# A change to a kernel

A Trainium2 kernel in raw Bass. Each change is traced through the code before it is run; then its result is given, and at the end why.

## The inputs

From the reference program:

~~~python
kernel_name = 'mk_conv_seq_d1_conv_nhwc64_d2a6d4'
_drawn_inputs = setup_inputs
def setup_inputs(seed: int = 0):
    np.random.seed(seed)
    _w = jnp.asarray
    def _rec_inputs():
        import jax
        import jax.numpy as jnp
        _gk = jax.random.key(seed)
        x = -7.109e-05 + 0.9999 * jax.random.normal(jax.random.fold_in(_gk, 1), (64, 128, 128, 64), jnp.float32)
        return x
    x = _rec_inputs()
    def _L0_conv_setup():
        import jax, jax.numpy as jnp
        import numpy as np
        B, H, W, C = (64, 128, 128, 64)
        BN_EPS = 0.001
        key = jax.random.key(seed)
        ks = jax.random.split(key, 12)
        u = lambda k, shape: jax.random.uniform(k, shape, jnp.float32, -0.05, 0.05)
        return {'x': jax.random.normal(ks[0], (B, H, W, C), jnp.float32), 'gamma': jnp.ones((C,), jnp.float32), 'beta': jnp.zeros((C,), jnp.float32), 'moving_mean': jax.random.normal(ks[1], (C,), jnp.float32) * 0.1, 'moving_var': jnp.ones((C,), jnp.float32) + jax.random.uniform(ks[2], (C,), jnp.float32) * 0.1, 'Wq': u(ks[3], (C, C)), 'bq': jnp.zeros((C,), jnp.float32), 'Wk': u(ks[4], (C, C)), 'bk': jnp.zeros((C,), jnp.float32), 'Wv': u(ks[5], (C, C)), 'bv': jnp.zeros((C,), jnp.float32), 'Wo': u(ks[6], (C, C)), 'bo': jnp.zeros((C,), jnp.float32)}
    _L0_conv_all = _L0_conv_setup()
    _L0_conv_in = {k: v for k, v in _L0_conv_all.items() if k in ('gamma', 'beta', 'moving_mean', 'moving_var', 'Wq', 'bq', 'Wk', 'bk', 'Wv', 'bv', 'Wo', 'bo', )}
    del _L0_conv_all
    return {
        "x": x,
        "L0_conv_gamma": _L0_conv_in["gamma"],
        "L0_conv_beta": _L0_conv_in["beta"],
        "L0_conv_moving_mean": _L0_conv_in["moving_mean"],
        "L0_conv_moving_var": _L0_conv_in["moving_var"],
        "L0_conv_Wq": _L0_conv_in["Wq"],
        "L0_conv_bq": _L0_conv_in["bq"],
        "L0_conv_Wk": _L0_conv_in["Wk"],
        "L0_conv_bk": _L0_conv_in["bk"],
        "L0_conv_Wv": _L0_conv_in["Wv"],
        "L0_conv_bv": _L0_conv_in["bv"],
        "L0_conv_Wo": _L0_conv_in["Wo"],
        "L0_conv_bo": _L0_conv_in["bo"],
    }
def setup_inputs(seed=0):
    import zlib
    import numpy as np
    out = dict(_drawn_inputs(seed))
    spreads = {'L0_conv_gamma': (1.0, 0.2),
     'L0_conv_beta': (0.0, 0.1),
     'L0_conv_bq': (0.0, 0.8),
     'L0_conv_bk': (0.0, 0.8),
     'L0_conv_bv': (0.0, 0.348),
     'L0_conv_bo': (0.0, 0.1)}
    factors = {'L0_conv_moving_var': 4.037, 'L0_conv_Wq': 8.0, 'L0_conv_Wk': 8.0, 'L0_conv_Wv': 7.619}
    for name, (base, spread) in spreads.items():
        noise = np.random.default_rng([zlib.crc32(name.encode()), seed]).standard_normal(out[name].shape)
        drawn = base * np.exp(spread * noise) if base else spread * noise
        out[name] = jnp.asarray(drawn.astype(out[name].dtype))
    for name, factor in factors.items():
        out[name] = (out[name] * factor).astype(out[name].dtype)
    return out
~~~

## The kernel

This version passes the check below.

~~~python
from contextlib import ExitStack
import concourse.bass as bass
from concourse import mybir
F32 = mybir.dt.float32
ALU = mybir.AluOpType
ACT = mybir.ActivationFunctionType
AX_X = mybir.AxisListType.X
BN_EPS = 0.001
GROUP = 4
RING = 4
DMA_INC = 16
def build(nc: bass.Bass, x, gamma, beta, mean, var, wq, bq, wk, bk, wv, bv, wo, bo, out):
    B, H, W, C = x.shape
    PAIRS = GROUP // 2
    N = B * H // GROUP
    VW = C + 2
    SCALE = float(C) ** -0.5
    assert W == 128 and 2 * C == 128 and N % RING == 0 and N >= 3 * RING
    x_groups = x.rearrange("b h w c -> (b h) w c").rearrange("(g s) w c -> g w s c", s=GROUP)
    out_groups = out.rearrange("b h w c -> (b h) w c").rearrange("(g s) w c -> g w s c", s=GROUP)
    with ExitStack() as ctx:
        def sb(name, shape):
            return ctx.enter_context(nc.sbuf_tensor(name, shape, F32))
        def psum(name):
            return ctx.enter_context(nc.psum_tensor(name, [128, 512], F32))
        def sem(name):
            return ctx.enter_context(nc.semaphore(name))
        def sem_ring(name):
            return [sem(f"{name}{i}") for i in range(RING)]
        x_in = sb("x_in", [128, RING, GROUP, C])
        xT = sb("xT", [128, 2, PAIRS, W])
        gT = sb("gT", [128, PAIRS, W])
        v_aug = sb("v_aug", [128, RING, GROUP, VW])
        probs = sb("probs", [128, GROUP, W])
        probsT = sb("probsT", [128, GROUP, W])
        row_max = sb("row_max", [128, RING, GROUP])
        top = sb("top", [128, RING, GROUP])
        neg_top = sb("neg_top", [128, RING, GROUP])
        inv_sum = sb("inv_sum", [128, RING, GROUP])
        attn = sb("attn", [128, RING, GROUP, C])
        resid = sb("resid", [128, RING, GROUP, C])
        y = sb("y", [128, RING, GROUP, C])
        ident = sb("ident", [128, 128])
        w_g = sb("w_g", [128, 2, C])
        w_v = sb("w_v", [128, 2, C + 1])
        g_bias = sb("g_bias", [128, 1])
        t_bias = sb("t_bias", [128, 1])
        a_row = sb("a_row", [128, C])
        r_row = sb("r_row", [128, C])
        w_raw = sb("w_raw", [C, 4, C])
        w_fold = sb("w_fold", [C, 3, C])
        w_foldT = sb("w_foldT", [C, 3, 2, C])
        norm_col = sb("norm_col", [C, 4])
        norm_row = sb("norm_row", [128, 5, C])
        bias_col = sb("bias_col", [C, 3])
        bias_fold = sb("bias_fold", [C, 3])
        bias_wide = sb("bias_wide", [C, 2, 128])
        ab_col = sb("ab_col", [C, 2])
        b_row = sb("b_row", [128, C])
        col_tmp = sb("col_tmp", [C, 3])
        row_tmp = sb("row_tmp", [128, 3, C])
        turns_ps, g_ps, v_ps, probsT_ps = (psum(n) for n in ("turns_ps", "g_ps", "v_ps", "probsT_ps"))
        xT_ps = attn_ps = turns_ps
        score_ps = [ctx.enter_context(nc.psum_tensor(f"score_ps{i}", [128, 2, 512], F32)) for i in range(2)]
        x_loaded = sem_ring("x_loaded")
        y_stored = sem_ring("y_stored")
        xT_made = sem_ring("xT_made")
        g_made = sem_ring("g_made")
        v_made = sem_ring("v_made")
        scores_made = sem_ring("scores_made")
        probsT_made = sem_ring("probsT_made")
        attn_made = sem_ring("attn_made")
        xT_kept = sem_ring("xT_kept")
        max_found = sem_ring("max_found")
        top_found = sem_ring("top_found")
        neg_top_found = sem_ring("neg_top_found")
        sum_inverted = sem_ring("sum_inverted")
        attn_kept = sem_ring("attn_kept")
        g_kept = sem_ring("g_kept")
        v_kept = sem_ring("v_kept")
        probs_found = sem_ring("probs_found")
        probsT_kept = sem_ring("probsT_kept")
        x_scaled = sem_ring("x_scaled")
        resid_found = sem_ring("resid_found")
        y_found = sem_ring("y_found")
        params_loaded = sem("params_loaded")
        pool_const = sem("pool_const")
        dve_setup = sem("dve_setup")
        pe_setup = sem("pe_setup")
        act_setup = sem("act_setup")
        COL_VAR, ROW_VAR, FOLDED, TRANSPOSED, BIASED, WIDE, DVE_READY = 1, 2, 15, 16, 17, 18, 28
        PARAM_DMAS = 4 + 4 + 5 + 3
        def uses(r, n):
            return r + (n // RING + 1)
        def parts(n):
            return n % RING
        block = ctx.enter_context(nc.Block())
        def pipeline(eng, step):
            for t in range(-2, RING):
                step(0, t, True)
            with eng.Fori(1, N // RING - 1) as r:
                for t in range(RING):
                    step(r, t, False)
            for t in range(RING + 1):
                step(N // RING - 1, t, True)
        def exists(r, n, peeled):
            return not peeled or 0 <= RING * r + n < N
        @block.sync
        def _(sp):
            for i, w in enumerate((wq, wk, wv, wo)):
                sp.dma_start(w_raw[:, i, :], w).then_inc(params_loaded, DMA_INC)
            for i, v in enumerate((gamma, beta, mean, var)):
                sp.dma_start(norm_col[:, i:i + 1], v.rearrange("(c o) -> c o", o=1)).then_inc(params_loaded, DMA_INC)
            for i, v in enumerate((gamma, beta, mean, var, bo)):
                sp.dma_start(norm_row[:, i, :], v.rearrange("(o c) -> o c", o=1).broadcast_to([128, C])).then_inc(params_loaded, DMA_INC)
            for i, v in enumerate((bq, bk, bv)):
                sp.dma_start(bias_col[:, i:i + 1], v.rearrange("(c o) -> c o", o=1)).then_inc(params_loaded, DMA_INC)
            def load(r, n, peeled):
                if not exists(r, n, peeled):
                    return
                if not (peeled and RING * r + n < RING):
                    sp.wait_ge(xT_made[parts(n)], uses(r, n - RING))
                    sp.wait_ge(resid_found[parts(n)], uses(r, n - RING))
                sp.dma_start(x_in[:, parts(n), :, :], x_groups[r * RING + n]).then_inc(x_loaded[parts(n)], DMA_INC)
            def store(r, n, peeled):
                if not exists(r, n, peeled):
                    return
                sp.wait_ge(y_found[parts(n)], uses(r, n))
                sp.dma_start(out_groups[r * RING + n], y[:, parts(n), :, :]).then_inc(y_stored[parts(n)], DMA_INC)
            for n in range(RING):
                load(0, n, True)
            def step(r, t, peeled):
                if not (peeled and RING * r + t + RING + 2 < RING):
                    load(r, t + RING + 2, peeled)
                store(r, t - 1, peeled)
            for t in range(-2, RING):
                step(0, t, True)
            with sp.Fori(1, N // RING - 2) as r:
                for t in range(RING):
                    step(r, t, False)
            for t in range(RING):
                step(N // RING - 2, t, True)
            for t in range(RING + 1):
                step(N // RING - 1, t, True)
            for s in y_stored:
                sp.wait_ge(s, DMA_INC * (N // RING))
        @block.gpsimd
        def _(pool):
            nc.gpsimd.memset(ident[:], 0.0).then_inc(pool_const, 1)
            nc.gpsimd.memset(w_g[:], 0.0).then_inc(pool_const, 1)
            nc.gpsimd.memset(w_v[:], 0.0).then_inc(pool_const, 1)
            nc.gpsimd.memset(v_aug[:], 1.0).then_inc(pool_const, 1)
            pool.wait_ge(pool_const, 4)
            nc.gpsimd.affine_select(out=ident[:], in_=ident[:], compare_op=ALU.not_equal, fill=1.0, base=0,
                                    pattern=[[-1, 128]], channel_multiplier=1).then_inc(pool_const, 1)
            a_b = a_row[:, None, :].broadcast_to([128, GROUP, C])
            r_b = r_row[:, None, :].broadcast_to([128, GROUP, C])
            pool.wait_ge(dve_setup, DVE_READY)
            def step(r, t, peeled):
                n = t + 2
                if exists(r, n, peeled):
                    s = parts(n)
                    pool.wait_ge(x_loaded[s], DMA_INC * uses(r, n))
                    if not (peeled and RING * r + n < RING):
                        pool.wait_ge(y_found[s], uses(r, n - RING))
                    nc.gpsimd.tensor_tensor(resid[:, s], x_in[:, s], a_b, ALU.mult).then_inc(x_scaled[s], 1)
                    pool.wait_ge(x_scaled[s], uses(r, n))
                    nc.gpsimd.tensor_tensor(resid[:, s], resid[:, s], r_b, ALU.add).then_inc(resid_found[s], 1)
                n = t - 1
                if exists(r, n, peeled):
                    s = parts(n)
                    pool.wait_ge(resid_found[s], uses(r, n))
                    pool.wait_ge(attn_kept[s], uses(r, n))
                    if not (peeled and RING * r + n < RING):
                        pool.wait_ge(y_stored[s], DMA_INC * uses(r, n - RING))
                    nc.gpsimd.tensor_tensor(y[:, s], attn[:, s], resid[:, s], ALU.add).then_inc(y_found[s], 1)
            pipeline(pool, step)
        @block.scalar
        def _(act):
            act.wait_ge(dve_setup, ROW_VAR)
            nc.scalar.activation(col_tmp[:, 1:2], col_tmp[:, 0:1], ACT.Sqrt).then_inc(act_setup, 1)
            nc.scalar.activation(row_tmp[:, 1, :], row_tmp[:, 0, :], ACT.Sqrt).then_inc(act_setup, 1)
            def step(r, t, peeled):
                n = t - 1
                if exists(r, n, peeled):
                    s = parts(n)
                    act.wait_ge(probsT_made[s], uses(r, n))
                    nc.scalar.activation(probsT[:], probsT_ps[:], ACT.Copy).then_inc(probsT_kept[s], 1)
                n = t + 1
                if exists(r, n, peeled):
                    s = parts(n)
                    act.wait_ge(g_made[s], uses(r, n))
                    nc.scalar.activation(gT[:], g_ps[:, 0:PAIRS * W], ACT.Identity,
                                         bias=g_bias[:, 0:1]).then_inc(g_kept[s], 1)
                    act.wait_ge(v_made[s], uses(r, n))
                    nc.scalar.activation(v_aug[:, s, :, 0:C + 1],
                                         v_ps[:, 0:GROUP * (C + 1)].rearrange("p (s c) -> p s c", s=GROUP),
                                         ACT.Copy).then_inc(v_kept[s], 1)
                n = t
                if exists(r, n, peeled):
                    s = parts(n)
                    act.wait_ge(neg_top_found[s], uses(r, n))
                    for q in range(GROUP):
                        last = nc.scalar.activation(probs[:, q, :], score_ps[n % 2][:, q % 2, q // 2 * W:(q // 2 + 1) * W], ACT.Exp,
                                                    bias=neg_top[:, s, q:q + 1])
                    last.then_inc(probs_found[s], 1)
            act.wait_ge(dve_setup, DVE_READY)
            pipeline(act, step)
        @block.vector
        def _(dve):
            done = [0]
            def chain(ins):
                done[0] += 1
                ins.then_inc(dve_setup, 1)
                dve.wait_ge(dve_setup, done[0])
            dve.wait_ge(params_loaded, DMA_INC * PARAM_DMAS)
            chain(nc.vector.tensor_scalar(col_tmp[:, 0:1], norm_col[:, 3:4], BN_EPS, None, ALU.add))
            chain(nc.vector.tensor_scalar(row_tmp[:, 0, :], norm_row[:, 3, :], BN_EPS, None, ALU.add))
            assert done[0] == ROW_VAR
            dve.wait_ge(act_setup, 2)
            chain(nc.vector.reciprocal(col_tmp[:, 2:3], col_tmp[:, 1:2]))
            chain(nc.vector.tensor_tensor(ab_col[:, 0:1], col_tmp[:, 2:3], norm_col[:, 0:1], ALU.mult))
            chain(nc.vector.tensor_tensor(ab_col[:, 1:2], ab_col[:, 0:1], norm_col[:, 2:3], ALU.mult))
            chain(nc.vector.tensor_tensor(ab_col[:, 1:2], norm_col[:, 1:2], ab_col[:, 1:2], ALU.subtract))
            chain(nc.vector.reciprocal(row_tmp[:, 2, :], row_tmp[:, 1, :]))
            chain(nc.vector.tensor_tensor(a_row[:], row_tmp[:, 2, :], norm_row[:, 0, :], ALU.mult))
            chain(nc.vector.tensor_tensor(b_row[:], a_row[:], norm_row[:, 2, :], ALU.mult))
            chain(nc.vector.tensor_tensor(b_row[:], norm_row[:, 1, :], b_row[:], ALU.subtract))
            chain(nc.vector.tensor_tensor(b_row[:], b_row[:], norm_row[:, 4, :], ALU.add))
            chain(nc.vector.tensor_scalar(w_fold[:, 0, :], w_raw[:, 0, :], ab_col[:, 0:1], SCALE, ALU.mult, ALU.mult))
            chain(nc.vector.tensor_scalar(w_fold[:, 1, :], w_raw[:, 1, :], ab_col[:, 0:1], None, ALU.mult))
            chain(nc.vector.tensor_scalar(w_fold[:, 2, :], w_raw[:, 2, :], ab_col[:, 0:1], None, ALU.mult))
            dve.wait_ge(pe_setup, 1)
            chain(nc.vector.tensor_tensor(bias_fold[:], xT_ps[0:C, 0:3], bias_col[:], ALU.add))
            assert done[0] == FOLDED
            dve.wait_ge(pe_setup, 2)
            chain(nc.vector.tensor_copy(w_foldT[:], g_ps[0:C, 0:3 * 2 * C].rearrange("p (k h c) -> p k h c", k=3, h=2)))
            assert done[0] == TRANSPOSED
            chain(nc.vector.tensor_scalar(bias_fold[:, 0:1], bias_fold[:, 0:1], SCALE, None, ALU.mult))
            assert done[0] == BIASED
            chain(nc.vector.tensor_copy(bias_wide[:], bias_fold[:, 0:3:2, None].broadcast_to([C, 2, 128])))
            assert done[0] == WIDE
            dve.wait_ge(pe_setup, 3)
            dve.wait_ge(pool_const, 5)
            for h in range(2):
                p = slice(h * C, (h + 1) * C)
                chain(nc.vector.tensor_copy(w_g[p, h, :], v_ps[p, 0:C]))
                chain(nc.vector.tensor_copy(w_v[p, h, 1:C + 1], v_ps[p, C:2 * C]))
                chain(nc.vector.tensor_copy(w_v[p, h, 0:1], v_ps[p, 2 * C + 1:2 * C + 2]))
            chain(nc.vector.tensor_copy(g_bias[:], v_ps[:, 2 * C:2 * C + 1]))
            chain(nc.vector.tensor_copy(t_bias[:], v_ps[:, 2 * C + 2:2 * C + 3]))
            chain(nc.vector.tensor_tensor(r_row[:], v_ps[:, 3 * C:4 * C], b_row[:], ALU.add))
            chain(nc.vector.tensor_copy(col_tmp[:, 0:1], col_tmp[:, 1:2]))
            assert done[0] == DVE_READY, done[0]
            def step(r, t, peeled):
                n = t
                if exists(r, n, peeled):
                    s = parts(n)
                    dve.wait_ge(scores_made[s], uses(r, n))
                    nc.vector.tensor_reduce(row_max[:, s, :], score_ps[n % 2][:, :, 0:PAIRS * W].rearrange("p h (k w) -> p k h w", k=PAIRS),
                                            AX_X, ALU.max).then_inc(max_found[s], 1)
                    dve.wait_ge(max_found[s], uses(r, n))
                    dve.wait_ge(v_kept[s], uses(r, n))
                    nc.vector.scalar_tensor_tensor(out=top[:, s, :], in0=v_aug[:, s, :, 0], scalar=t_bias[:, 0:1],
                                                   in1=row_max[:, s, :], op0=ALU.add, op1=ALU.add).then_inc(top_found[s], 1)
                    dve.wait_ge(top_found[s], uses(r, n))
                    nc.vector.scalar_tensor_tensor(out=neg_top[:, s, :], in0=v_aug[:, s, :, 0], scalar=t_bias[:, 0:1],
                                                   in1=top[:, s, :], op0=ALU.add, op1=ALU.subtract).then_inc(neg_top_found[s], 1)
                n = t + 2
                if exists(r, n, peeled):
                    s = parts(n)
                    dve.wait_ge(xT_made[s], uses(r, n))
                    nc.vector.tensor_copy(xT[:, n % 2], xT_ps[:, 0:PAIRS * W].rearrange("p (k w) -> p k w", k=PAIRS)) \
                        .then_inc(xT_kept[s], 1)
                n = t - 1
                if exists(r, n, peeled):
                    s = parts(n)
                    dve.wait_ge(attn_made[s], uses(r, n))
                    rows = attn_ps[:, 0:GROUP * (C + 1)].rearrange("p (s c) -> p s c", s=GROUP)
                    nc.vector.reciprocal(inv_sum[:, s, :], rows[:, :, C]).then_inc(sum_inverted[s], 1)
                    dve.wait_ge(sum_inverted[s], uses(r, n))
                    if not (peeled and RING * r + n < RING):
                        dve.wait_ge(y_found[s], uses(r, n - RING))
                    nc.vector.tensor_tensor(attn[:, s], rows[:, :, 0:C],
                                            inv_sum[:, s, :, None].broadcast_to([128, GROUP, C]),
                                            ALU.mult).then_inc(attn_kept[s], 1)
            pipeline(dve, step)
        @block.tensor
        def _(pe):
            pe.wait_ge(dve_setup, FOLDED - 1)
            for i in range(3):
                last = nc.tensor.matmul(xT_ps[0:C, i:i + 1], w_raw[:, i, :], ab_col[:, 1:2], start=True, stop=True)
            last.then_inc(pe_setup, 1)
            pe.wait_ge(pool_const, 5)
            for i in range(3):
                for h in range(2):
                    last = nc.tensor.transpose(g_ps[0:C, (2 * i + h) * C:(2 * i + h + 1) * C], w_fold[:, i, :],
                                               ident[0:C, 0:C])
            last.then_inc(pe_setup, 1)
            pe.wait_ge(dve_setup, WIDE)
            wqT, wkT, wvT = (w_foldT[:, i].rearrange("p h c -> p (h c)") for i in range(3))
            for o, lhsT, rhs in ((0, wqT, w_foldT[:, 1, 0, :]),
                                 (C, wvT, w_raw[:, 3, :]),
                                 (2 * C, wkT, bias_fold[:, 0:1]),
                                 (2 * C + 1, wqT, bias_fold[:, 1:2]),
                                 (2 * C + 2, bias_wide[:, 0, :], bias_fold[:, 1:2]),
                                 (3 * C, bias_wide[:, 1, :], w_raw[:, 3, :])):
                last = nc.tensor.matmul(v_ps[:, o:o + rhs.shape[1]], lhsT, rhs, start=True, stop=True)
            last.then_inc(pe_setup, 1)
            pe.wait_ge(dve_setup, DVE_READY)
            w_g_all = w_g[:].rearrange("p h c -> p (h c)")
            w_v_all = w_v[:].rearrange("p h c -> p (h c)")
            def step(r, t, peeled):
                n = t
                if exists(r, n, peeled):
                    s = parts(n)
                    pe.wait_ge(g_kept[s], uses(r, n))
                    for q in (0, 1, 2, 3):
                        k, h = q // 2, q % 2
                        p = slice(h * C, (h + 1) * C)
                        last = nc.tensor.matmul(score_ps[n % 2][:, h, k * W:(k + 1) * W], gT[p, k, :], xT[p, n % 2, k, :],
                                                start=True, stop=True)
                    last.then_inc(scores_made[s], 1)
                n = t + 2
                if exists(r, n, peeled):
                    s = parts(n)
                    pe.wait_ge(x_loaded[s], DMA_INC * uses(r, n))
                    if not (peeled and RING * r + n < RING):
                        pe.wait_ge(attn_kept[s], uses(r, n - RING))
                    elif RING * r + n > 0:
                        pe.wait_ge(xT_kept[parts(n - 1)], uses(r, n - 1))
                    for k in range(PAIRS):
                        last = nc.tensor.transpose(xT_ps[:, k * W:(k + 1) * W],
                                                   x_in[:, s, 2 * k:2 * k + 2, :].rearrange("p s c -> p (s c)"), ident[:])
                    last.then_inc(xT_made[s], 1)
                n = t - 1
                if exists(r, n, peeled):
                    s = parts(n)
                    pe.wait_ge(probs_found[s], uses(r, n))
                    for q in range(GROUP):
                        last = nc.tensor.transpose(probsT_ps[:, q * W:(q + 1) * W], probs[:, q, :], ident[:])
                    last.then_inc(probsT_made[s], 1)
                n = t + 1
                if exists(r, n, peeled):
                    s = parts(n)
                    pe.wait_ge(xT_kept[s], uses(r, n))
                    nc.tensor.matmul(g_ps[:, 0:PAIRS * W], w_g_all, xT[:, n % 2].rearrange("p k w -> p (k w)"),
                                     start=True, stop=True).then_inc(g_made[s], 1)
                    if not (peeled and RING * r + n < 1):
                        pe.wait_ge(v_kept[parts(n - 1)], uses(r, n - 1))
                    for k in range(PAIRS):
                        last = nc.tensor.matmul(v_ps[:, k * 2 * (C + 1):(k + 1) * 2 * (C + 1)], xT[:, n % 2, k, :], w_v_all,
                                                start=True, stop=True)
                    last.then_inc(v_made[s], 1)
                n = t - 1
                if exists(r, n, peeled):
                    s = parts(n)
                    pe.wait_ge(probsT_kept[s], uses(r, n))
                    if peeled and RING * r + n == N - 1:
                        pe.wait_ge(v_kept[s], uses(r, n))
                    if not (peeled and RING * r + n + 3 >= N):
                        pe.wait_ge(xT_kept[parts(n + 3)], uses(r, n + 3))
                    else:
                        pe.wait_ge(attn_kept[parts(n - 1)], uses(r, n - 1))
                    for q in range(GROUP):
                        last = nc.tensor.matmul(attn_ps[:, q * (C + 1):(q + 1) * (C + 1)], probsT[:, q, :],
                                                v_aug[:, s, q, 1:VW], start=True, stop=True)
                    last.then_inc(attn_made[s], 1)
            pipeline(pe, step)
_PARAMS = ["gamma", "beta", "moving_mean", "moving_var", "Wq", "bq", "Wk", "bk", "Wv", "bv", "Wo", "bo"]
def kernel(**inputs):
    import numpy as np
    import concourse.bacc as bacc
    from concourse.bass_utils import run_bass_kernel_spmd
    nc = bacc.Bacc("TRN2", target_bir_lowering=False, num_devices=1)
    arrays, aps = {}, []
    for name in ["x"] + ["L0_conv_" + p for p in _PARAMS]:
        a = np.ascontiguousarray(inputs[name])
        arrays[f"in_{name}"] = a
        aps.append(nc.dram_tensor(f"in_{name}", a.shape, mybir.dt.from_np(a.dtype), kind="ExternalInput").ap())
    aps.append(nc.dram_tensor("out_0", inputs["x"].shape, F32, kind="ExternalOutput").ap())
    build(nc, *aps)
    r = run_bass_kernel_spmd(nc, [arrays], core_ids=[0])
    return r.results[0]["out_0"]
~~~

## The check

Each version is built for the chip and then run in the instruction-level simulator with its race detector on. The run must end, and the outputs must be finite and agree with the reference within bounds. A version can fail by a data race, a semaphore race, a deadlock, NaN or inf, wrong values, a read of memory that it has not written, or a refusal by the build. The simulator fills memory that was never written with NaN and refuses most reads of bytes that still belong to an earlier tile.

## Change 1, to the kernel above

~~~diff
--- before.py
+++ after.py
@@ -32,7 +32,7 @@
         gT = sb("gT", [128, PAIRS, W])
         v_aug = sb("v_aug", [128, RING, GROUP, VW])
         probs = sb("probs", [128, GROUP, W])
-        probsT = sb("probsT", [128, GROUP, W])
+        probsT = sb("probsT", [128, 2, GROUP, W])
         row_max = sb("row_max", [128, RING, GROUP])
         top = sb("top", [128, RING, GROUP])
         neg_top = sb("neg_top", [128, RING, GROUP])
@@ -101,7 +101,7 @@
             with eng.Fori(1, N // RING - 1) as r:
                 for t in range(RING):
                     step(r, t, False)
-            for t in range(RING + 1):
+            for t in range(RING + 2):
                 step(N // RING - 1, t, True)
         def exists(r, n, peeled):
             return not peeled or 0 <= RING * r + n < N
@@ -132,7 +132,7 @@
             def step(r, t, peeled):
                 if not (peeled and RING * r + t + RING + 2 < RING):
                     load(r, t + RING + 2, peeled)
-                store(r, t - 1, peeled)
+                store(r, t - 2, peeled)
             for t in range(-2, RING):
                 step(0, t, True)
             with sp.Fori(1, N // RING - 2) as r:
@@ -140,7 +140,7 @@
                     step(r, t, False)
             for t in range(RING):
                 step(N // RING - 2, t, True)
-            for t in range(RING + 1):
+            for t in range(RING + 2):
                 step(N // RING - 1, t, True)
             for s in y_stored:
                 sp.wait_ge(s, DMA_INC * (N // RING))
@@ -166,7 +166,7 @@
                     nc.gpsimd.tensor_tensor(resid[:, s], x_in[:, s], a_b, ALU.mult).then_inc(x_scaled[s], 1)
                     pool.wait_ge(x_scaled[s], uses(r, n))
                     nc.gpsimd.tensor_tensor(resid[:, s], resid[:, s], r_b, ALU.add).then_inc(resid_found[s], 1)
-                n = t - 1
+                n = t - 2
                 if exists(r, n, peeled):
                     s = parts(n)
                     pool.wait_ge(resid_found[s], uses(r, n))
@@ -185,7 +185,7 @@
                 if exists(r, n, peeled):
                     s = parts(n)
                     act.wait_ge(probsT_made[s], uses(r, n))
-                    nc.scalar.activation(probsT[:], probsT_ps[:], ACT.Copy).then_inc(probsT_kept[s], 1)
+                    nc.scalar.activation(probsT[:, n % 2], probsT_ps[:].rearrange("p (s w) -> p s w", s=GROUP), ACT.Copy).then_inc(probsT_kept[s], 1)
                 n = t + 1
                 if exists(r, n, peeled):
                     s = parts(n)
@@ -272,7 +272,7 @@
                     dve.wait_ge(xT_made[s], uses(r, n))
                     nc.vector.tensor_copy(xT[:, n % 2], xT_ps[:, 0:PAIRS * W].rearrange("p (k w) -> p k w", k=PAIRS)) \
                         .then_inc(xT_kept[s], 1)
-                n = t - 1
+                n = t - 2
                 if exists(r, n, peeled):
                     s = parts(n)
                     dve.wait_ge(attn_made[s], uses(r, n))
@@ -321,25 +321,27 @@
                         last = nc.tensor.matmul(score_ps[n % 2][:, h, k * W:(k + 1) * W], gT[p, k, :], xT[p, n % 2, k, :],
                                                 start=True, stop=True)
                     last.then_inc(scores_made[s], 1)
+                n = t - 1
+                if exists(r, n, peeled):
+                    s = parts(n)
+                    pe.wait_ge(probs_found[s], uses(r, n))
+                    if not (peeled and RING * r + n < 1):
+                        pe.wait_ge(probsT_kept[parts(n - 1)], uses(r, n - 1))
+                    for q in range(GROUP):
+                        last = nc.tensor.transpose(probsT_ps[:, q * W:(q + 1) * W], probs[:, q, :], ident[:])
+                    last.then_inc(probsT_made[s], 1)
                 n = t + 2
                 if exists(r, n, peeled):
                     s = parts(n)
                     pe.wait_ge(x_loaded[s], DMA_INC * uses(r, n))
-                    if not (peeled and RING * r + n < RING):
-                        pe.wait_ge(attn_kept[s], uses(r, n - RING))
+                    if not (peeled and RING * r + n < RING + 1):
+                        pe.wait_ge(attn_kept[parts(n - 5)], uses(r, n - 5))
                     elif RING * r + n > 0:
                         pe.wait_ge(xT_kept[parts(n - 1)], uses(r, n - 1))
                     for k in range(PAIRS):
                         last = nc.tensor.transpose(xT_ps[:, k * W:(k + 1) * W],
                                                    x_in[:, s, 2 * k:2 * k + 2, :].rearrange("p s c -> p (s c)"), ident[:])
                     last.then_inc(xT_made[s], 1)
-                n = t - 1
-                if exists(r, n, peeled):
-                    s = parts(n)
-                    pe.wait_ge(probs_found[s], uses(r, n))
-                    for q in range(GROUP):
-                        last = nc.tensor.transpose(probsT_ps[:, q * W:(q + 1) * W], probs[:, q, :], ident[:])
-                    last.then_inc(probsT_made[s], 1)
                 n = t + 1
                 if exists(r, n, peeled):
                     s = parts(n)
@@ -352,18 +354,16 @@
                         last = nc.tensor.matmul(v_ps[:, k * 2 * (C + 1):(k + 1) * 2 * (C + 1)], xT[:, n % 2, k, :], w_v_all,
                                                 start=True, stop=True)
                     last.then_inc(v_made[s], 1)
-                n = t - 1
+                n = t - 2
                 if exists(r, n, peeled):
                     s = parts(n)
                     pe.wait_ge(probsT_kept[s], uses(r, n))
-                    if peeled and RING * r + n == N - 1:
-                        pe.wait_ge(v_kept[s], uses(r, n))
-                    if not (peeled and RING * r + n + 3 >= N):
-                        pe.wait_ge(xT_kept[parts(n + 3)], uses(r, n + 3))
+                    if not (peeled and RING * r + n + 4 >= N):
+                        pe.wait_ge(xT_kept[s], uses(r, n + 4))
                     else:
                         pe.wait_ge(attn_kept[parts(n - 1)], uses(r, n - 1))
                     for q in range(GROUP):
-                        last = nc.tensor.matmul(attn_ps[:, q * (C + 1):(q + 1) * (C + 1)], probsT[:, q, :],
+                        last = nc.tensor.matmul(attn_ps[:, q * (C + 1):(q + 1) * (C + 1)], probsT[:, n % 2, q, :],
                                                 v_aug[:, s, q, 1:VW], start=True, stop=True)
                     last.then_inc(attn_made[s], 1)
             pipeline(pe, step)
~~~

### Trace

Step 1. The hunks, in order.
- `probsT` grows from `[128, GROUP, W]` to `[128, 2, GROUP, W]`, 2 KiB more per partition.
- `pipeline` and the SP tail run `range(RING + 2)` in the last round.
- SP `store` moves from group t-1 to t-2.
- Pool: the block adding `attn` and `resid` into `y` moves from t-1 to t-2. The resid block stays at t+2, ahead of it.
- ACT: the copy of `probsT_ps` goes to slot `n % 2`.
- DVE: the `inv_sum`/`attn` block moves to t-2.
- PE: the `probs` transposes move ahead of the `x` transposes and gain a wait on `probsT_kept` of n-1. The `x` transposes wait on `attn_kept` of n-5. The attention matmuls move to t-2 and wait on `xT_kept` of n+4, and the wait on `v_kept` for N-1 goes.

Step 2. Shape of `probsT`. ACT writes `probsT[:, n % 2]`, [128, 4, 128], from `probsT_ps[:].rearrange("p (s w) -> p s w", s=GROUP)`, also [128, 4, 128]. The PE reads `probsT[:, n % 2, q, :]`, [128, 128], written by ACT under the same index. These are legal operands, and 2 KiB is small growth.

Step 3. Reuse of `probsT`. Copy n=2 overwrites slot 0, which attention matmul 0 read. PE step 2 ends with attention 0, and PE step 3 starts the transposes of group 2, whose `probsT_made[2]` ACT awaits. The Trainium skill's page TensorE: Matmul & The Clock Gate says matmuls start and complete in program order, so the increment follows the read. That closes the slot.

Step 4. Reuse of `probsT_ps`. Transposes of group 1 at PE step 2 wait `probsT_kept[parts(0)]` for `uses(0, 0)` = 1, the copy of group 0. In the loop, r=1, t=0: n=-1, then n-1=-2, slot 2, value 1+(-1)+1 = 1, which is group 2's first use. Index and count agree. Group 0 skips the wait, and `probsT_ps` has no setup use.

Step 5. `turns_ps` carries both `xT_ps` and `attn_ps`; is the alternation kept?
- PE step 2 writes x group 4. The condition `RING * r + n < RING + 1` is true for 4, so it waits `xT_kept[3]` ≥ 1; no attention result precedes it.
- Attention 0 then waits `xT_kept[0]` ≥ `uses(0, 4)` = 2, so DVE has drained group 4.
- PE step 3 writes x group 5 after `attn_kept[parts(0)]` ≥ 1.
- Middle, r=1, t=0: n=2, n-5=-3, slot 1, value 1, meaning group 1; correct for x group 6.
- Tail: x group N-1 is written at t=1 and attention N-5 waits `xT_kept` for N-1. Attention N-4 takes the else branch and waits `attn_kept` of N-5.

No two engines meet in that bank.

Step 6. The removed `v_kept[s]` wait at N-1. Attention N-1 reads `v_aug`. DVE waits `v_kept[s]` before `neg_top`, ACT waits `neg_top_found` before Exp, and the PE waits `probs_found` of N-1 before its transposes. The order survives through that chain.

Step 7. Reuse of `v_aug`. ACT overwrites slot 0 with group 4 after `v_made[0]`=2, from PE step 3. Attention 0 ran at PE step 2. Program order of matmuls closes it.

Step 8. `probs` and `score_ps`. Exp of t follows the ACT wait on `probsT_made` of t-1, so `probs` is free. Scores t reuse the bank of t-2, whose `probs_found` the PE awaited at step t-1. Both hold.

Step 9. Pool: what does the one-step shift do to the wait inside the resid block? At step t the first block handles n=t+2 and runs `pool.wait_ge(y_found[s], uses(r, n - RING))`. That is group t+2-4 = t-2. The second block now handles n = t-2, and only its `.then_inc(y_found[s], 1)` raises that semaphore. By hand:
- t=-2, -1, 0, 1: n = 0, 1, 2, 3. `RING * r + n < RING` holds, so the wait is skipped. The second block has n = -4 to -1, which do not exist.
- t=2: n=4, s=0. `peeled and 4 < 4` is false, so Pool first waits `x_loaded[0]` ≥ 32, then `y_found[0]` ≥ `uses(0, 0)` = 1.

So far `y_found[0]` is 0. The `y` of group 0 is the second block of this same t=2, later in Pool's own stream. Before the change it was handled at t=1, one step earlier than the wait.

Step 10. Could anything else raise `y_found[0]`, or could Pool run past the wait? The name is incremented in one place, the Pool `y` add. The wait sits in Pool's instruction stream ahead of that add, and the add is the very thing awaited. It is not a matter of timing: Pool waits on itself on every schedule.

Step 11. Does Pool get that far? `x_loaded[0]` ≥ 32 needs load group 4. SP issues it at its t=-2, after `xT_made[0]` ≥ 1 and `resid_found[0]` ≥ 1. The latter comes from Pool's t=-2, where resid group 0 is written without the `y_found` wait. Load 4 therefore completes and Pool reaches the `y_found[0]` wait.

Step 12. Consequence elsewhere. SP's store of group 0, at its t=2, waits `y_found[0]` ≥ 1 for ever. DVE completes attention 0 to 3 and stops at the one for group 4 on `dve.wait_ge(y_found[s], ...)`, if it gets there; it also needs later loads that SP cannot issue. No output is stored.

Step 13. Weighing. The PSUM, `probsT` and `v_aug` orders hold, and no unordered access was found before Pool's step t=2. The fault in step 9 is certain: the resid block for group 4 waits on a `y` add that stands behind it on the same engine, because t+2 and t-2 now share a ring slot of 4. The forecast is a hang in the first peeled round.

Verdict before the run: it deadlocks (chance of passing: 2 in 100).

### Result

The version deadlocked.

~~~text
DeadlockException: Deadlock detected!
simulate(): machine quiescent with 16 timeline(s) still parked — deadlock:
  core 0 I-232: parked on SemWait { wait: SyncWait { sync_type: semaphore, id: 180, ant_name: Some("y_found0"), wait_mode: sem_ge_imm, wait_value: Some(1), wait_reg: None }, receive_overhead_ns: 35 }
  core 0 I-421: parked on SemWait { wait: SyncWait { sync_type: semaphore, id: 115, ant_name: Some("g_made3"), wait_mode: sem_ge_reg, wait_value: None, wait_reg: Some("Activation_tmp_396") }, receive_overhead_ns: 8 }
  core 0 I-645: parked on SemWait { wait: SyncWait { sync_type: semaphore, id: 108, ant_name: Some("xT_made0"), wait_mode: sem_ge_reg, wait_value: None, wait_reg: Some("DVE_tmp_642") }, receive_overhead_ns: 7 }
[cut]
~~~

## Trying a fix

Step 9 found this fault. I-232 is parked on `y_found0` for immediate value 1: Pool's resid block for group 4 awaits the group 0 add that stands behind it at t=2. Swapping Pool's two blocks supplies that increment first and keeps the shift to t-2.

~~~diff
--- before.py
+++ after.py
@@ -158,4 +158,12 @@
             pool.wait_ge(dve_setup, DVE_READY)
             def step(r, t, peeled):
+                n = t - 2
+                if exists(r, n, peeled):
+                    s = parts(n)
+                    pool.wait_ge(resid_found[s], uses(r, n))
+                    pool.wait_ge(attn_kept[s], uses(r, n))
+                    if not (peeled and RING * r + n < RING):
+                        pool.wait_ge(y_stored[s], DMA_INC * uses(r, n - RING))
+                    nc.gpsimd.tensor_tensor(y[:, s], attn[:, s], resid[:, s], ALU.add).then_inc(y_found[s], 1)
                 n = t + 2
                 if exists(r, n, peeled):
@@ -167,12 +175,4 @@
                     pool.wait_ge(x_scaled[s], uses(r, n))
                     nc.gpsimd.tensor_tensor(resid[:, s], resid[:, s], r_b, ALU.add).then_inc(resid_found[s], 1)
-                n = t - 2
-                if exists(r, n, peeled):
-                    s = parts(n)
-                    pool.wait_ge(resid_found[s], uses(r, n))
-                    pool.wait_ge(attn_kept[s], uses(r, n))
-                    if not (peeled and RING * r + n < RING):
-                        pool.wait_ge(y_stored[s], DMA_INC * uses(r, n - RING))
-                    nc.gpsimd.tensor_tensor(y[:, s], attn[:, s], resid[:, s], ALU.add).then_inc(y_found[s], 1)
             pipeline(pool, step)
         @block.scalar
~~~

At step t Pool adds `y` of t-2 before it waits for that add and refills its `resid` slot. The new risk is a longer cycle: load t+6 now also awaits attention t-2. That attention needs `xT_kept` of t+2, whose load SP issued at step t-4, and the add needs the store of t-6, also issued at t-4. Every chain leads back to earlier steps. Counts, buffers and sizes stay the same, so a pass is likely; a hidden fault remains possible. Chance of passing: 93 in 100.

The patched version passed the check.

The run confirms the swap: the version passed in the simulator and was not run on a chip. The patch cures the fault, since the wait on `y_found` stays and its increment now precedes it. The `resid` multiply of group t+2 now stands behind the `y` add of t-2 in Pool's stream, and one slot of a ring of 4 allows no overlap of the two. The shift to t-2 is kept. One sentence before the run is wrong in its "now also": load t+6 awaited attention t-2 in the first kernel too, through `resid_found` of t+2 and `y_found` of t-2. What moved is that DVE handles that attention one step later.

## Why change 1 failed

The deciding rule comes from the code: where a wait and its only increment share one instruction stream, the increment must stand first. Before the change, the add at `n = t - 1` ran group 0 at t=1, a step before the wait. A chip would hang too (not run); the Trainium skill's page Debugging Trainium Hangs lists an unsatisfiable set of semaphore waits as a cause.

The trace in hindsight. The forecast was right. Step 9 decided it, and steps 10 and 11 made it certain.

Step 12 is false about SP, and its hedged clause about DVE did not come to pass. "SP's store of group 0, at its t=2, waits `y_found[0]` ≥ 1 for ever": in that step the load of group 8 comes first and parks on `resid_found[0]` ≥ 2, so the store is never reached. DVE "stops at the one for group 4 on `dve.wait_ge(y_found[s], ...)`", hedged there: it does finish attention 0 to 3, but parks earlier in its step 6, on `xT_made[0]` for group 8. By the code that wait asks for 3.

No engine of the failing run got further than the loop's first round, so by itself it does not settle the loop and tail orders in steps 4 and 5; the patched version, whose PE, DVE and ACT lines are the same, ran through both.

To carry over. When a pipeline change delays a stage, recheck every wait on that stage's semaphore in the same engine's stream: once the two blocks are a full ring apart in one step, the incrementing block must stand first.
